# A change to a kernel

A Trainium2 kernel in raw Bass. Each change is traced through the code before it is run; then its result is given, and at the end why.

## The inputs

From the reference program:

~~~python
kernel_name = 'mk_flamingo_gated_d2_seqx_r8_9a874c'
~~~

The reference program's inputs, by name, type and shape:

~~~text
x: float32 [16, 64, 256]
ctx_512: float32 [16, 64, 64]
g_xattn: float32 [2]
g_ffn: float32 [2]
L0_ffn_wq_gate: int32 [704, 256]
L0_ffn_s_gate: float32 [704]
L0_ffn_wq_up: int32 [704, 256]
L0_ffn_s_up: float32 [704]
L0_ffn_wq_down: int32 [256, 704]
L0_ffn_s_down: float32 [256]
L1_xattn_Wc: float32 [256, 256]
L1_xattn_bc: float32 [256]
L1_ffn_gate_w: float32 [32, 256]
L1_ffn_w_gate_proj: float32 [32, 96, 256]
L1_ffn_w_up_proj: float32 [32, 96, 256]
L1_ffn_w_down_proj: float32 [32, 256, 96]
~~~

## The kernel

This version passes the check below. Parts that the changes do not touch are left out, as marked.

~~~python
from contextlib import ExitStack
import concourse.bass as bass
from concourse import mybir
ALU = mybir.AluOpType
ACT = mybir.ActivationFunctionType
AX = mybir.AxisListType
F32 = mybir.dt.float32
F32R = mybir.dt.float32r
I32 = mybir.dt.int32
P = 128
DM = 256
KC = DM // P
TT = 8
TOK = TT * P
HT = TT // 2
BATCH = 16
SEQ = 64
KEYS = 64
G = 4
BLK = 512
EXPERTS = 32
INNER = 96
TOPK = 8
EPQ = 4
CPQ = EPQ * INNER // P
QUADS = EXPERTS // EPQ
WPACK = 3 * DM
EPS = 1e-5
ZERO_POINT = 128.0
HIDDEN = 704
F0 = (HIDDEN + P - 1) // P
MC = EXPERTS * INNER // P
NEG = -3.0e38
VW = 72
VPAD = 80
RING = 3
SLOTS = 6
WRAW = 3
QP = 4
QT = TT // QP
QTOK = TOK // QP
PASS = tuple((q * F0, (q + 1) * F0) for q in range(QP)) + tuple((QP * F0 + h * MC, QP * F0 + (h + 1) * MC)
                                                              for h in range(2))
MOE0 = QP * F0
STEPS = MOE0 + 2 * MC
LOADS = F0 + 2 * MC
GB, UB, MASK = 0, 1, 7
DB = ((2, 2),) * QP + ((2, 3), (4, 5))
SB, PB, VB, MB = 4, 5, 6, 7
SB2 = 3
BACK = ((2, 3, 2, 3), (2, 3, 6, 0))
TWO = 12
X_TWO = 2
ALONE = 15
BESIDE = {0: (((0, 15),), ((0, 16),)), 1: (((0, 17),), ()), 2: (((0, 18),), ((0, 19),)), 3: (((0, 20),), ()),
# ... lines 56 to 63 left out
START = {14: 0, 27: 1}
ROUTED = (22, 44)
BACK_AT = {7: 0, 13: 1, 19: 2, 25: 3}
PREP = 3
LAG = {"y": (4, 5), "project": (5, 6), "residual": (6, 7), "apply": (7, 8), "turn": (7, 9), "split": (8, 10),
       "logits": (8, 10)}
def due(stage, h, i):
    t, odd = divmod(i - LAG[stage][h], 2)
    return [] if odd or not 0 <= t < HT else [h * HT + t]
def beside(s, place):
    return BESIDE[s][place] if s in BESIDE else ()
def pass_of(s):
    return next(p for p, (a, b) in enumerate(PASS) if a <= s < b)
def first(s):
    return s == PASS[pass_of(s)][0]
def last(s):
    return s + 1 == PASS[pass_of(s)][1]
def tokens(p):
    return slice(p * QTOK, (p + 1) * QTOK) if p < QP else slice((p - QP) * BLK, (p - QP + 1) * BLK)
def tiles(p):
    return range(p * QT, (p + 1) * QT) if p < QP else range((p - QP) * HT, (p - QP + 1) * HT)
def backs(p):
    return p * QT if p < QP else TT + (p - QP) * HT
def width(s):
    return QTOK if s < MOE0 else BLK
def quad(s):
    return (s - PASS[pass_of(s)][0]) // CPQ
class Chain:
    def __init__(self, eng, sem):
        self.eng, self.sem, self.n = eng, sem, 0
    def mark(self, ins):
        ins.then_inc(self.sem, 1)
        self.n += 1
        return self.n
    def wait(self, value=None):
        self.eng.wait_ge(self.sem, self.n if value is None else value)
    def link(self, ins):
        self.mark(ins)
        self.wait()
class Attention:
    def __init__(self, layer, kv_heads, vbd, sb, sem):
        self.layer, self.hk = layer, kv_heads
        self.d = DM // G // kv_heads
        self.ns = kv_heads * KEYS
        self.npair = kv_heads // 2
        self.units = 4 if layer == 0 else 2
# ... lines 110 to 127 left out
        self.scored = sem(n + "scored")
# ... lines 129 to 146 left out
        self.chain = sem(n + "chain")
    def tile(self, n):
        return n // self.units
    def values_of(self, pair, b):
        at = (pair * BATCH + b) * VW
        return self.vbd[:, at:at + VW]
    def diagonal(self, half, start, step, n):
        size = BATCH * VW
        return self.vbd[half, start:start + self.npair * (size + step)].rearrange(
            "p (j r) -> p j r", r=size + step)[:, :, 0:size].rearrange("p j (b w) -> p j b w", w=VW)[:, :, :, 0:n]
    def part(self, n):
        u = n % self.units
        return (u // 2, [u % 2]) if self.layer == 0 else (u, [0, 1])
    def doubled(self, n):
        return self.layer == 0 and n < TWO
    def p_before(self, n):
        return n - 2 if self.layer == 0 and n <= TWO else n - 1
    def s_before(self, n):
        return n - 2 if self.layer == 0 else n - 1
    def s_bank(self, n):
        return SB2 if self.layer == 0 and n % 2 else SB
    def p_bank(self, n):
        return GB if self.doubled(n) and n % 2 else PB
    def v_bank(self, q):
        return UB if self.layer == 0 and 2 * q < TWO and q % 2 else VB
    def v_before(self, q):
        return q - 2 if self.layer == 0 and 2 * q <= TWO else q - 1
    def x_bank(self, t):
        if self.layer == 0:
            return DB[0][0] if t < X_TWO else MB
        return MB if t < HT else SB
    def m_bank(self, t):
        if self.layer == 0:
            return MB
        return SB2 if t < HT else PB
# ... lines 182 to 201 left out
class Route:
    def __init__(self, sem):
        self.gw_split = sem("r_gw_split")
        self.logits_done = sem("r_logits_done")
        self.d_ready = sem("r_d_ready")
        self.e_ready = sem("r_e_ready")
        self.w_ready = sem("r_w_ready")
        self.wt_done = sem("r_wt_done")
        self.wt_hi = sem("r_wt_hi")
        self.wt_lo = sem("r_wt_lo")
        self.sel_loaded = sem("r_sel_loaded")
        self.sel_ready = sem("r_sel_ready")
        self.spread_done = sem("r_spread_done")
        self.chain = sem("r_chain")
def build(nc, x_in, ctx_t, ctx_in, g_xattn, g_ffn, w0, s_gate, s_up, s_down, wc_t, bc, gate_t, w1, ident_in,
          kmask0, kmask1, sel_in, out):
    with ExitStack() as stack:
        def sb(name, shape, dt=F32):
            return stack.enter_context(nc.sbuf_tensor(name, shape, dt))
        def sem(name):
            return stack.enter_context(nc.semaphore(name))
        kbd = sb("kbd", [P, RING, 2, 2, 512], F32R)
        vbd0 = sb("vbd0", [P, 4 * BATCH * VW + VPAD])
        vbd1 = sb("vbd1", [P, 2 * BATCH * VW + VPAD])
        A = [Attention(0, 8, vbd0, sb, sem), Attention(1, 4, vbd1, sb, sem)]
        F = Feed(sem)
        R = Route(sem)
        x = sb("x", [P, TT, DM])
        ident = sb("ident", [P, P])
        ctx_k = sb("ctx_k", [P, BATCH, KEYS])
        kh = sb("kh", [P, BATCH, KEYS], F32R)
        kl = sb("kl", [P, BATCH, KEYS])
        ctx_v = sb("ctx_v", [P, BATCH, 64])
        tg = sb("tg", [P, 4])
        sg = sb("sg", [P, F0])
        su = sb("su", [P, F0])
        sgh = sb("sgh", [P, F0])
        suh = sb("suh", [P, F0])
        sd = sb("sd", [P, KC])
        sdt = sb("sdt", [P, KC])
        wc = sb("wc", [P, KC, DM])
        bcb = sb("bcb", [P, DM])
        gw = sb("gw", [P, KC, EXPERTS])
        gwh = sb("gwh", [P, KC, EXPERTS], F32R)
        gwl = sb("gwl", [P, KC, EXPERTS], F32R)
        neghalf = sb("neghalf", [P, TT])
        one = sb("one", [P, 1])
# ... lines 249 to 276 left out
        wl = sb("wl", [P, SLOTS, WPACK], F32R)
        s_t = sb("s_t", [P, 2, BLK])
        t_t = sb("t_t", [P, 2, BLK])
        h_t = sb("h_t", [P, 2, BLK])
        hh = sb("hh", [P, 2, BLK], F32R)
        hl = sb("hl", [P, 2, BLK], F32R)
        ot = sb("ot", [P, KC, BLK])
        lg = sb("lg", [P, HT, EXPERTS])
        rep = sb("rep", [P, HT, EXPERTS])
        ew = sb("ew", [P, HT, EXPERTS])
        top = sb("top", [P, HT, TOPK])
        esum = sb("esum", [P, HT])
        sel_raw = ot[0:2 * EXPERTS].rearrange("p k n -> p (k n)")
        sel = sb("sel", [2 * EXPERTS, QUADS * P], F32R)
        wts = sb("wts", [2 * EXPERTS, 2, BLK], F32R)
        bank = [stack.enter_context(nc.psum_tensor(f"bank{i}", [P, 512], F32)) for i in range(8)]
        x_loaded = [sem("x_loaded0"), sem("x_loaded1")]
        k_loaded = [sem("k_loaded0"), sem("k_loaded1")]
        m_loaded = sem("m_loaded")
        v_loaded = sem("v_loaded")
        i_loaded = sem("i_loaded")
        g_loaded = sem("g_loaded")
        w_const = sem("w_const")
        neg_ready = sem("neg_ready")
        tanh_ready = sem("tanh_ready")
        kh_ready = sem("kh_ready")
        kl_ready = sem("kl_ready")
        v_zeroed = [sem("v_zeroed0"), sem("v_zeroed1")]
        k0_ready = sem("k0_ready")
        bcb_ready = sem("bcb_ready")
        scales_ready = sem("scales_ready")
        suh_ready = sem("suh_ready")
        sdt_ready = sem("sdt_ready")
        stored = sem("stored")
        block = stack.enter_context(nc.Block())
        def keys(ops, a, t, r, ready):
            b = slice(2 * t, 2 * t + 2)
            shape = [P, 2, a.hk, KEYS]
            part = kh[:].bitcast(F32) if r == 0 else kl[:]
            slot = (a.layer * TT + t) % RING
            return ops.tensor_tensor(kbd[:, slot, r, :, 0:a.ns].rearrange("p b (h t) -> p b h t", t=KEYS),
                                     part[:, b, :].unsqueeze(2).to_broadcast(shape),
                                     a.kmask[:].unsqueeze(1).unsqueeze(3).to_broadcast(shape), ALU.mult
                                     ).then_inc(ready, 1)
        def value_ones(eng, ops, a):
            for e in range(2):
                ops.memset(a.diagonal(slice(64 * e, 64 * e + 64), 64 + e, 2, 1), 1.0).then_inc(a.ones_ready, 1)
                eng.wait_ge(a.ones_ready, e + 1)
        @block.sync
        def _(sp):
            x_v = x_in.rearrange("(t p) d -> p t d", p=P)
            out_v = out.rearrange("(t p) d -> p t d", p=P)
            kt = ctx_t.rearrange("p (b t) -> p b t", t=KEYS)
            sp.dma_start(x[:, 0:2, :], x_v[:, 0:2, :]).then_inc(x_loaded[0], 16)
            for half in range(2):
                sp.dma_start(ctx_k[64 * half:64 * half + 64, 0:4], kt[:, 0:4]).then_inc(k_loaded[0], 16)
            sp.dma_start(A[0].kmask[:], kmask0).then_inc(m_loaded, 16)
            sp.dma_start(ident[:], ident_in).then_inc(i_loaded, 16)
            for half in range(2):
                sp.dma_start(ctx_k[64 * half:64 * half + 64, 4:BATCH], kt[:, 4:BATCH]).then_inc(k_loaded[1], 16)
            sp.dma_start(x[:, 2:TT, :], x_v[:, 2:TT, :]).then_inc(x_loaded[1], 16)
            for dst, src in ((tg[:, 0:2], g_xattn), (tg[:, 2:4], g_ffn)):
                sp.dma_start(dst, src.rearrange("(a n) -> a n", a=1).to_broadcast([P, 2])).then_inc(g_loaded, 16)
            for half in range(2):
                sp.dma_start(ctx_v[64 * half:64 * half + 64], ctx_in.rearrange("b t d -> t b d")
                             ).then_inc(v_loaded, 16)
            def load(i):
                if i >= WRAW:
                    sp.wait_ge(F.wf_ready if i - WRAW < F0 else F.w_split, i - WRAW + 1)
                dst, src = (wrawi, w0[i:i + 1]) if i < F0 else (wraw, w1[(i - F0) % MC:(i - F0) % MC + 1])
                sp.dma_start(dst[:, i % WRAW, :], src.rearrange("a p n -> (a p) n")).then_inc(F.w_loaded[i % WRAW], 16)
            for i in range(2):
                load(i)
            for dst, src in ((sg[:], s_gate), (su[:], s_up), (sd[:], s_down),
                             (wc[:], wc_t.rearrange("(k p) n -> p k n", p=P)),
                             (bcb[:], bc.rearrange("(a n) -> a n", a=1).to_broadcast([P, DM])),
                             (gw[:], gate_t.rearrange("(k p) n -> p k n", p=P)), (A[1].kmask[:], kmask1)):
                sp.dma_start(dst, src).then_inc(w_const, 16)
            sp.dma_start(sel_raw, sel_in).then_inc(R.sel_loaded, 16)
            def store(t0, t1):
                for t in range(t0, t1):
                    sp.wait_ge(F.x_done, TT + t + 1)
                    sp.dma_start(out_v[:, t, :], x[:, t, :]).then_inc(stored, 16)
            for i in range(2, LOADS):
                if i == LOADS - MC + 12:
                    store(0, HT)
                load(i)
            store(HT, TT)
            sp.wait_ge(stored, 16 * TT)
        @block.gpsimd
        def _(pool):
            ops = nc.gpsimd
            def power(a, t0, t1):
                pool.wait_ge(a.var_ready, t1)
                ops.tensor_scalar(ve[:, t0:t1].unsqueeze(2), mv[:, t0:t1, 1:2], EPS, None, ALU.add
                                  ).then_inc(a.eps_ready, t1 - t0)
                pool.wait_ge(a.eps_ready, t1)
                ops.tensor_tensor(rstd[:, t0:t1], ve[:, t0:t1], neghalf[:, 0:t1 - t0], ALU.pow
                                  ).then_inc(a.pow_ready, t1 - t0)
                pool.wait_ge(a.pow_ready, t1)
                for t in range(t0, t1):
                    ops.tensor_scalar(nmr[:, t:t + 1], mv[:, t, 0:1], rstd[:, t:t + 1], -1.0, ALU.mult, ALU.mult
                                      ).then_inc(a.rstd_ready, 1)
            def power2(a, t):
                pool.wait_ge(a.var2_ready, t + 1)
                if t:
                    pool.wait_ge(a.xm_ready, t)
                elif a.layer == 1:
                    pool.wait_ge(A[0].xm_ready, TT)
                ops.tensor_scalar(ve2[:], mv2[:, 1:2], EPS, None, ALU.add).then_inc(a.eps2_ready, 1)
                pool.wait_ge(a.eps2_ready, t + 1)
                ops.tensor_tensor(rstd2[:], ve2[:], neghalf[:, 0:1], ALU.pow).then_inc(a.pow2_ready, 1)
                pool.wait_ge(a.pow2_ready, t + 1)
                ops.tensor_scalar(nmr2[:], mv2[:, 0:1], rstd2[:], -1.0, ALU.mult, ALU.mult
                                  ).then_inc(a.rstd2_ready, 1)
            def q_split(a, t):
                src = xn[:].rearrange("p (g d) -> p g d", g=G)
                pool.wait_ge(a.xn_ready, t + 1)
                if t:
                    pool.wait_ge(a.q_transposed, t)
                elif a.layer == 1:
                    pool.wait_ge(A[0].q_transposed, TT)
                ops.tensor_tensor(qs[:, :, 0, :], src, one[:].unsqueeze(2).to_broadcast([P, G, 64]), ALU.mult
                                  ).then_inc(a.qh_ready, 1)
                pool.wait_ge(a.qh_ready, t + 1)
                ops.tensor_tensor(qs[:, :, 1, :], src, qs[:, :, 0, :].bitcast(F32), ALU.subtract
                                  ).then_inc(a.q_split, 1)
            def key_part(a, t, r):
                if a.layer == 1 and t == 0 and r == 0:
                    pool.wait_ge(w_const, 16 * 7)
                old = a.layer * TT + t - RING
                if old >= TT:
                    pool.wait_ge(A[1].scored, A[1].units * (old - TT + 1))
                elif old >= 0:
                    pool.wait_ge(A[0].scored, A[0].units * (old + 1))
                keys(ops, a, t, r, a.k_ready)
            def w_low(i):
                src = wf[:, i % 2, :] if i < F0 else wraw[:, i % WRAW, :]
                pool.wait_ge(F.wh_ready, i + 1)
                slot = (i if i < F0 else i - F0) % SLOTS
                ops.tensor_tensor(wl[:, slot, :], src, wh[:, slot, :].bitcast(F32), ALU.subtract
                                  ).then_inc(F.w_split, 1)
            def tick0(n):
                a, (t, u) = A[0], divmod(n, 4)
                if u == 0 and t + 2 < TT:
                    key_part(a, t + 2, 0)
                if n == 3:
                    pool.wait_ge(kh_ready, 2)
                    ops.tensor_tensor(kl[:, 8:BATCH], ctx_k[:, 8:BATCH], kh[:, 8:BATCH].bitcast(F32), ALU.subtract
                                      ).then_inc(kl_ready, 1)
                if u == 1 and t + 2 < TT:
                    power(a, t + 2, t + 3)
                    if n == 9:
                        pool.wait_ge(kl_ready, 3)
                    key_part(a, t + 2, 1)
                if u == 2 and 0 <= t - 1 < TT:
                    pool.wait_ge(a.y_done, 2 * t)
                    ops.tensor_tensor(x[:, t - 1, :], x[:, t - 1, :], yt[:, (t - 1) % 2, :], ALU.add).then_inc(a.x_done, 1)
                if u == 3 and 0 <= t - 1 < TT:
                    power2(a, t - 1)
# ... lines 437 to 441 left out
                if n == 12:
                    pool.wait_ge(scales_ready, 1)
                    ops.tensor_tensor(suh[:], sgh[:], su[:], ALU.mult).then_inc(suh_ready, 1)
                if n >= 4 and (n - 4) % 3 == 0 and (n - 4) // 3 < F0:
                    w_low((n - 4) // 3)
            def tick1(h, i):
# ... lines 448 to 460 left out
            def tick(k, n):
                tick0(n) if k == 0 else tick1(k - 1, n)
# ... lines 463 to 465 left out
            ops.memset(neghalf[:], -0.5).then_inc(neg_ready, 1)
            pool.wait_ge(kh_ready, 1)
            ops.tensor_tensor(kl[:, 0:4], ctx_k[:, 0:4], kh[:, 0:4].bitcast(F32), ALU.subtract).then_inc(kl_ready, 1)
            pool.wait_ge(neg_ready, 2)
            power(A[0], 0, 2)
            q_split(A[0], 0)
            q_split(A[0], 1)
            pool.wait_ge(kl_ready, 1)
            pool.wait_ge(m_loaded, 16)
            for r in range(2):
                key_part(A[0], 1, r)
            pool.wait_ge(v_zeroed[0], 2)
            value_ones(pool, ops, A[0])
            pool.wait_ge(kh_ready, 2)
            ops.tensor_tensor(kl[:, 4:8], ctx_k[:, 4:8], kh[:, 4:8].bitcast(F32), ALU.subtract).then_inc(kl_ready, 1)
            pool.wait_ge(kl_ready, 2)
            for n in range(ALONE + 1):
                tick0(n)
            for s in range(STEPS):
# ... lines 485 to 488 left out
                m = s - MOE0 + PREP - 1
                if 0 <= m < 2 * MC:
                    pool.wait_ge(F.h_split, s)
                    w_low(F0 + m)
                for k, n in beside(s, 1):
                    tick(k, n + 1)
                if s == 6:
                    ops.memset(vbd1[:], 0.0).then_inc(v_zeroed[1], 1)
                    pool.wait_ge(v_zeroed[1], 1)
                    value_ones(pool, ops, A[1])
                if s + 2 in START:
                    pool.wait_ge(bcb_ready, 1)
                    t = START[s + 2] * HT
                    power(A[1], t, t + 2)
                    q_split(A[1], t)
                if s + 1 in START:
                    t = START[s + 1] * HT
                    power(A[1], t + 2, t + 4)
                    q_split(A[1], t + 1)
        @block.scalar
        def _(act):
            def copy(dst, src, scale=1.0):
                return nc.scalar.activation(dst, src, ACT.Copy, scale=scale)
            def values(a):
                act.wait_ge(v_zeroed[a.layer], 2 - a.layer)
                for e in range(2):
                    half = slice(64 * e, 64 * e + 64)
                    copy(a.diagonal(half, e * a.d, 2 * a.d, a.d),
                         ctx_v[half].rearrange("p b (j r) -> p j b r", r=2 * a.d)[:, :, :, e * a.d:(e + 1) * a.d],
                         tg[half, 0:1] if a.layer == 0 else 1.0).then_inc(a.v_ready, 1)
            def q_copy(a, t):
                act.wait_ge(a.q_transposed, t + 1)
                if t >= 2:
                    act.wait_ge(a.scored, a.units * (t - 1))
                elif a.layer == 1:
                    act.wait_ge(A[0].scored, A[0].total)
                copy(qt[:, t % 2], bank[a.m_bank(t)][:].rearrange("p (g b s) -> p b g s", b=2, s=SEQ)
                     ).then_inc(a.q_ready, 1)
            def layer_norm(a, t):
                act.wait_ge(a.rstd_ready, t + 1)
                if t:
                    act.wait_ge(a.q_split, t)
                elif a.layer == 1:
                    act.wait_ge(A[0].q_split, TT)
                nc.scalar.activation(xn[:].rearrange("p (g h d) -> p h g d", g=G, d=a.d),
                                     x[:, t, :].rearrange("p (h g d) -> p h g d", g=G, d=a.d), ACT.Identity,
                                     bias=nmr[:, t:t + 1], scale=rstd[:, t:t + 1]).then_inc(a.xn_ready, 1)
            def next_apply(a, t):
                act.wait_ge(a.rstd2_ready, t + 1)
                if t:
                    act.wait_ge(a.xt_done, t)
                elif a.layer == 1:
                    act.wait_ge(A[0].xt_done, TT)
                nc.scalar.activation(xm[:], x[:, t, :], ACT.Identity, bias=nmr2[:], scale=rstd2[:]
                                     ).then_inc(a.xm_ready, 1)
            def scales():
                act.wait_ge(w_const, 16 * 7)
                act.wait_ge(tanh_ready, 1)
                copy(sgh[:], sg[:], 0.5).then_inc(scales_ready, 1)
                copy(sdt[:], sd[:], tg[:, 2:3]).then_inc(sdt_ready, 1)
                copy(bcb[:], bcb[:], tg[:, 1:2]).then_inc(bcb_ready, 1)
            def exp(a, n):
                act.wait_ge(a.sub_done, n + 1)
                if n >= 2:
                    act.wait_ge(a.pt_done, n - 1)
                elif a.layer == 1:
                    act.wait_ge(A[0].pt_done, A[0].total)
                nc.scalar.activation(pt[:, n % 2, :], dt_[:, n % 2, :], ACT.Exp, scale=a.scale).then_inc(a.p_ready, 1)
            def pt_copy(a, n):
                act.wait_ge(a.pt_done, n + 1)
                if n >= 2:
                    act.wait_ge(a.av_done, n - 1)
                elif a.layer == 1:
                    act.wait_ge(A[0].av_done, A[0].total)
                for j in (0, 2):
                    copy(pts[:, n % 2, j:j + 2, :], bank[a.p_bank(n)][:, j * P:(j + 2) * P].rearrange(
                        "p (j c) -> p j c", c=P)).then_inc(a.pts_ready, 1)
            def yt_copy(t):
                a = A[1]
                act.wait_ge(a.yt_done, t + 1)
                if t:
                    act.wait_ge(a.proj_done, t)
                copy(yts[:], bank[a.m_bank(t)][:, 0:DM].rearrange("p (k c) -> p k c", c=P)).then_inc(a.yts_ready, 1)
            def x_high(a, t):
                act.wait_ge(a.xt_done, t + 1)
                if a.layer == 1:
                    act.wait_ge(F.u_done, PASS[t // QT][1])
                copy(xh[:, :, t * P:(t + 1) * P], bank[a.x_bank(t)][:, 0:DM].rearrange("p (k c) -> p k c", c=P)
                     ).then_inc(a.xh_ready, 1)
            def w_float(i):
                act.wait_ge(F.w_loaded[i % WRAW], 16 * (i // WRAW + 1))
                if i >= 2:
                    act.wait_ge(F.w_split, i - 1)
                nc.scalar.activation(wf[:, i % 2, :], wrawi[:, i % WRAW, :], ACT.Copy, bias=-ZERO_POINT
                                     ).then_inc(F.wf_ready, 1)
            def w_high(i):
                if i < F0:
                    act.wait_ge(F.wf_ready, i + 1)
                    src, slot = wf[:, i % 2, :], i
                else:
                    act.wait_ge(F.w_loaded[i % WRAW], 16 * (i // WRAW + 1))
                    act.wait_ge(F.dn_done, i + 1)
                    src, slot = wraw[:, i % WRAW, :], (i - F0) % SLOTS
                copy(wh[:, slot, :], src).then_inc(F.wh_ready, 1)
            def tick0(n):
                a, (t, u) = A[0], divmod(n, 4)
# ... lines 595 to 612 left out
                if n == 12:
                    act.wait_ge(R.sel_loaded, 16)
                    copy(sel[:], sel_raw).then_inc(R.sel_ready, 1)
                if n == 27:
                    values(A[1])
# ... lines 618 to 633 left out
            def tick(k, n):
                tick0(n) if k == 0 else tick1(k - 1, n)
            def gate(s):
                c, w = s % F0, width(s)
                act.wait_ge(F.g_done, s + 1)
                if s >= 2:
                    act.wait_ge(F.sg_done, s - 1)
                nc.scalar.activation(s_t[:, s % 2, 0:w], bank[GB][:, 0:w], ACT.Tanh,
                                     scale=sgh[:, c:c + 1] if s < MOE0 else 0.5).then_inc(F.s_ready, 1)
            def round_h(s):
                w = width(s)
                if s < MOE0:
                    act.wait_ge(F.m_done, s + 1)
                else:
                    act.wait_ge(F.h_full, s - MOE0 + 1)
                if s >= 2:
                    act.wait_ge(F.dn_done, s - 1)
                copy(hh[:, s % 2, 0:w], h_t[:, s % 2, 0:w]).then_inc(F.hh_ready, 1)
            def take_out(p):
                act.wait_ge(F.dn_done, PASS[p][1])
                if p:
                    act.wait_ge(F.back_done, backs(p))
                if p < QP:
                    act.wait_ge(R.sel_ready, 1)
                    act.wait_ge(sdt_ready, 1)
                    for h in range(KC):
                        copy(ot[:, h, 0:QTOK], bank[DB[p][h]][:, h * QTOK:(h + 1) * QTOK], sdt[:, h:h + 1]
                             ).then_inc(F.ot_act, 1)
                else:
                    copy(ot[:, 0, :], bank[DB[p][0]][:], tg[:, 3:4]).then_inc(F.ot_act, 1)
            def route_exp(h):
                act.wait_ge(R.d_ready, h + 1)
                nc.scalar.activation(ew[:], ew[:], ACT.Exp).then_inc(R.e_ready, 1)
            def route_high(h):
                act.wait_ge(R.wt_done, h + 1)
                copy(wts[0:EXPERTS, h, :], bank[PB][0:EXPERTS, :]).then_inc(R.wt_hi, 1)
            act.wait_ge(k_loaded[0], 32)
            copy(kh[:, 0:4], ctx_k[:, 0:4]).then_inc(kh_ready, 1)
            layer_norm(A[0], 0)
            layer_norm(A[0], 1)
            q_copy(A[0], 0)
            act.wait_ge(g_loaded, 32)
# ... lines 676 to 680 left out
            act.wait_ge(k_loaded[1], 32)
            copy(kh[:, 4:BATCH], ctx_k[:, 4:BATCH]).then_inc(kh_ready, 1)
            for n in range(1, ALONE + 1):
                tick0(n)
# ... lines 685 to 710 left out
        def _(dve):
            ops = nc.vector
            chains = [Chain(dve, a.chain) for a in A]
            routing = Chain(dve, R.chain)
            def ln_stats(a, t0, t1):
                c = chains[a.layer]
                for t in range(t0, t1):
                    done = c.mark(ops.bn_stats(stats[:, t, :], x[:, t, :]))
                c.wait(done)
                for t in range(t0, t1):
                    ops.bn_aggr(mv[:, t, :], stats[:, t, :]).then_inc(a.var_ready, 1)
            def maximum(a, n):
                dve.wait_ge(a.scored, n + 1)
                s = bank[a.s_bank(n)][:].rearrange("p (h t) -> p h t", t=KEYS)
                return chains[a.layer].mark(ops.reduce_max(mx[:, n % 2, :], s, AX.X))
            def shift(a, n, done):
                chains[a.layer].wait(done)
                if n >= 2:
                    dve.wait_ge(a.p_ready, n - 1)
                elif a.layer == 1:
                    dve.wait_ge(A[0].p_ready, A[0].total)
                ops.tensor_tensor(dt_[:, n % 2, :].rearrange("p (h t) -> p h t", t=KEYS),
                                  bank[a.s_bank(n)][:].rearrange("p (h t) -> p h t", t=KEYS),
                                  mx[:, n % 2, :].unsqueeze(2).to_broadcast([P, 8, KEYS]), ALU.subtract
                                  ).then_inc(a.sub_done, 1)
            def normalise(a, t, b2):
                c, q = chains[a.layer], 2 * t + b2
                dve.wait_ge(a.av_done, a.units // 2 * (q + 1))
                o = bank[a.v_bank(q)][:, 0:2 * P].rearrange("p (i c) -> p i c", c=P)
                rs = rc[:, b2, 0:2 * a.hk].rearrange("p (i h) -> p i h", i=2)
                c.link(ops.reciprocal(rs, o[:, :, 64:64 + a.hk]))
                if b2 == 0 and t >= 2:
                    dve.wait_ge(a.x_done if a.layer == 0 else a.yt_done, t - 1)
                elif b2 == 0 and a.layer == 1:
                    dve.wait_ge(A[0].x_done, TT - 1 + t)
                for g2 in range(2):
                    pi, po = slice(64 * g2, 64 * g2 + 64), slice(64 * b2, 64 * b2 + 64)
                    done = ops.tensor_tensor(
                        yt[po, t % 2].rearrange("p (h i g d) -> p i h g d", h=a.hk, i=2, g=2)[:, :, :, g2, :],
                        o[pi, :, 0:64].rearrange("p i (h d) -> p i h d", d=a.d),
                        rs[pi].unsqueeze(3).to_broadcast([64, 2, a.hk, a.d]), ALU.mult)
                done.then_inc(a.y_done, 1)
            def residual(t):
                a = A[1]
                dve.wait_ge(a.xb_ready, t + 1)
                dve.wait_ge(a.proj_done, t + 1)
                ops.scalar_tensor_tensor(x[:, t, :], bank[a.m_bank(t)][:, 0:DM], tg[:, 1:2], xb[:, t % 2, :],
                                         ALU.mult, ALU.add).then_inc(a.x_done, 1)
            def next_stats(a, t):
                c = chains[a.layer]
                dve.wait_ge(a.x_done, t + 1)
                c.link(ops.bn_stats(stats2[:], x[:, t, :]))
                if t:
                    dve.wait_ge(a.rstd2_ready, t)
                elif a.layer == 1:
                    dve.wait_ge(A[0].rstd2_ready, TT)
                ops.bn_aggr(mv2[:], stats2[:]).then_inc(a.var2_ready, 1)
            def x_low(a, t):
                dve.wait_ge(a.xh_ready, t + 1)
                tok = slice(t * P, (t + 1) * P)
                ops.tensor_tensor(xl[:, :, tok], bank[a.x_bank(t)][:, 0:DM].rearrange("p (k c) -> p k c", c=P),
                                  xh[:, :, tok].bitcast(F32), ALU.subtract).then_inc(a.xl_ready, 1)
            def tick0(n):
                a, (t, u) = A[0], divmod(n, 4)
                if n < a.total:
                    done = maximum(a, n)
                if n < TWO:
                    shift(a, n, done)
                if u == 0 and 0 <= t - 1 < TT:
                    normalise(a, t - 1, 0)
                if u == 1 and t + 2 < TT:
                    if t == 0:
                        dve.wait_ge(x_loaded[1], 16)
                    ln_stats(a, t + 2, t + 3)
                if u == 2 and 0 <= t - 1 < TT:
                    normalise(a, t - 1, 1)
                if u == 2 and 0 <= t - 2 < TT:
                    x_low(a, t - 2)
                if u == 3 and 0 <= t - 1 < TT:
                    next_stats(a, t - 1)
# ... lines 791 to 810 left out
            def tick(k, n):
                tick0(n) if k == 0 else tick1(k - 1, n)
            def gate(s):
                k, w = s % 2, width(s)
                dve.wait_ge(F.s_ready, s + 1)
                ops.scalar_tensor_tensor(t_t[:, k, 0:w], s_t[:, k, 0:w], 1.0, bank[GB][:, 0:w], ALU.add, ALU.mult
                                         ).then_inc(F.sg_done, 1)
            def multiply(s):
                k, w = s % 2, width(s)
                dve.wait_ge(F.u_done, s + 1)
                dve.wait_ge(F.sg_done, s + 1)
                if s < MOE0:
                    c = s % F0
                    dve.wait_ge(suh_ready, 1)
                    ops.scalar_tensor_tensor(h_t[:, k, 0:w], bank[UB][:, 0:w], suh[:, c:c + 1], t_t[:, k, 0:w],
                                             ALU.mult, ALU.mult).then_inc(F.m_done, 1)
                else:
                    ops.tensor_tensor(t_t[:, k, :], bank[UB][:], t_t[:, k, :], ALU.mult).then_inc(F.m_done, 1)
            def weigh(s):
                k = s % 2
                dve.wait_ge(F.m_done, s + 1)
                dve.wait_ge(R.spread_done, (pass_of(s) - QP) * QUADS + quad(s) + 1)
                ops.tensor_tensor(h_t[:, k, :], bank[MASK][:], t_t[:, k, :], ALU.mult).then_inc(F.h_full, 1)
            def split_h(s):
                k, w = s % 2, width(s)
                dve.wait_ge(F.hh_ready, s + 1)
                ops.tensor_tensor(hl[:, k, 0:w], h_t[:, k, 0:w], hh[:, k, 0:w].bitcast(F32), ALU.subtract
                                  ).then_inc(F.h_split, 1)
            def take_out(p):
                dve.wait_ge(F.dn_done, PASS[p][1])
                dve.wait_ge(F.back_done, backs(p))
                ops.tensor_scalar(ot[:, 1, :], bank[DB[p][1]][:], tg[:, 3:4], None, ALU.mult).then_inc(F.ot_dve, 1)
            def add_quarter(p):
                t0, t1 = p * QT, (p + 1) * QT
                dve.wait_ge(F.back_done, t1)
                ops.tensor_tensor(x[:, t0:t1, :], bank[DB[p][0]][:].rearrange("p (t d) -> p t d", d=DM),
                                  x[:, t0:t1, :], ALU.add).then_inc(F.x_done, QT)
            def add_tile(p, t):
                tile = tiles(p)[t]
                dve.wait_ge(F.back_done, backs(p) + t + 1)
                ops.tensor_tensor(x[:, tile, :], bank[BACK[p - QP][t]][:, 0:DM], x[:, tile, :], ALU.add).then_inc(F.x_done, 1)
            def route(h):
                dve.wait_ge(R.logits_done, h + 1)
# ... lines 854 to 866 left out
            def route_norm(h):
                dve.wait_ge(R.e_ready, h + 1)
                routing.link(ops.tensor_tensor(ew[:], ew[:], rep[:], ALU.mult))
                routing.link(ops.reduce_sum(esum[:], ew[:], AX.X))
                routing.link(ops.reciprocal(esum[:], esum[:]))
                ops.scalar_tensor_tensor(ew[:], ew[:], 0.5, esum[:].unsqueeze(2).to_broadcast([P, HT, EXPERTS]),
                                         ALU.mult, ALU.mult).then_inc(R.w_ready, 1)
            def route_low(h):
                dve.wait_ge(R.wt_hi, h + 1)
                ops.tensor_tensor(wts[EXPERTS:2 * EXPERTS, h, :], bank[PB][0:EXPERTS, :],
                                  wts[0:EXPERTS, h, :].bitcast(F32), ALU.subtract).then_inc(R.wt_lo, 1)
            ops.memset(vbd0[:, 0:4 * BATCH * VW // 2], 0.0).then_inc(v_zeroed[0], 1)
            dve.wait_ge(x_loaded[0], 16)
            ln_stats(A[0], 0, 2)
            dve.wait_ge(m_loaded, 16)
            dve.wait_ge(kh_ready, 1)
            keys(ops, A[0], 0, 0, k0_ready)
            dve.wait_ge(kl_ready, 1)
            keys(ops, A[0], 0, 1, k0_ready)
            for n in range(ALONE + 1):
# ... lines 887 to 920 left out
        def _(pe):
# ... lines 922 to 932 left out
                    done = nc.tensor.transpose(bank[a.m_bank(t)][:, g * P:(g + 1) * P],
                                               qs[:, g, :, :].rearrange("p r d -> p (r d)").bitcast(F32), ident[:])
                done.then_inc(a.q_transposed, 1)
            def scores(a, n):
                t = a.tile(n)
                if n % a.units == 0:
                    if a.layer == 0:
                        pe.wait_ge(a.k_ready if t else k0_ready, 2 * t if t else 2)
                    else:
                        pe.wait_ge(a.k_ready, 2 * (t + 1))
                    pe.wait_ge(a.q_ready, t + 1)
                if a.s_before(n) >= 0:
                    pe.wait_ge(a.sub_done, a.s_before(n) + 1)
                elif a.layer == 1:
                    pe.wait_ge(A[0].sub_done, A[0].total)
                b2, gps = a.part(n)
                slot = (a.layer * TT + t) % RING
                for i, gp in enumerate(gps):
                    for r in range(2):
                        done = nc.tensor.matmul(bank[a.s_bank(n)][:, i * a.ns:(i + 1) * a.ns],
                                                qt[:, t % 2, b2, 2 * gp:2 * gp + 2, :].rearrange("p g s -> p (g s)"),
                                                kbd[:, slot, r, b2, 0:a.ns], start=(r == 0), stop=(r == 1))
                done.then_inc(a.scored, 1)
            def p_transposes(a, n):
                pe.wait_ge(a.p_ready, n + 1)
                if a.p_before(n) >= 0:
                    pe.wait_ge(a.pts_ready, 2 * (a.p_before(n) + 1))
                elif a.layer == 1:
                    pe.wait_ge(A[0].pts_ready, 2 * A[0].total)
                if a.layer == 1 and n >= 2 * HT:
                    t, u = divmod(n, 2)
                    if u == 0 and t + 1 < TT:
                        pe.wait_ge(a.q_ready, t + 2)
                    if u == 0 and t - 3 >= HT:
                        pe.wait_ge(a.x_done, t - 2)
                    if u == 1 and t - 2 >= HT:
                        pe.wait_ge(a.yts_ready, t - 1)
                for j in range(4):
                    done = nc.tensor.transpose(bank[a.p_bank(n)][:, j * P:(j + 1) * P],
                                               pt[:, n % 2, j * P:(j + 1) * P], ident[:])
                done.then_inc(a.pt_done, 1)
            def values(a, n):
                b2, gps = a.part(n)
                t = a.tile(n)
# ... lines 977 to 991 left out
            def y_transposes(t):
                a = A[1]
                pe.wait_ge(a.y_done, 2 * (t + 1))
                if t % HT:
                    pe.wait_ge(a.x_done, t)
                pe.wait_ge(a.q_ready, (t // HT + 1) * HT)
                if t >= HT:
                    pe.wait_ge(a.pts_ready, 2 * min(2 * t + 5, a.total))
                for k in range(KC):
                    done = nc.tensor.transpose(bank[a.m_bank(t)][:, k * P:(k + 1) * P], yt[:, t % 2, k * P:(k + 1) * P],
                                               ident[:])
                done.then_inc(a.yt_done, 1)
            def project(t):
                a = A[1]
                pe.wait_ge(a.yts_ready, t + 1)
                if t >= HT:
                    pe.wait_ge(a.pts_ready, 2 * min(2 * t + 6, a.total))
                for k in range(KC):
                    done = nc.tensor.matmul(bank[a.m_bank(t)][:, 0:DM], yts[:, k, :], wc[:, k, :], start=(k == 0),
                                            stop=(k == KC - 1))
                done.then_inc(a.proj_done, 1)
# ... lines 1013 to 1044 left out
            def tick0(n):
                a, (t, u) = A[0], divmod(n, 4)
                if u == 2 and t + 1 < TT:
                    q_transposes(a, t + 1)
                if u == 1 and 0 <= t - 2 < TT:
                    x_transposes(a, t - 2)
                if n + 1 < a.total:
                    scores(a, n + 1)
                if 0 <= n - 2 < a.total:
                    values(a, n - 2)
                if n < a.total:
                    p_transposes(a, n)
# ... lines 1057 to 1078 left out
            def tick(k, n):
                tick0(n) if k == 0 else tick1(k - 1, n)
            def product(o, w_sl, slot, rh, rl, first, stop, reopened=False):
                nc.tensor.matmul(o, wh[:, slot, w_sl], rh, start=first, stop=False, skip_group_check=reopened)
                nc.tensor.matmul(o, wh[:, slot, w_sl], rl, start=False, stop=False, skip_group_check=reopened)
                return nc.tensor.matmul(o, wl[:, slot, w_sl], rh, start=False, stop=stop, skip_group_check=reopened)
            def slot_of(s):
                return (s % F0 if s < MOE0 else s - MOE0) % SLOTS
            def gate(s):
# ... lines 1088 to 1090 left out
                elif s >= MOE0:
                    pe.wait_ge(F.w_split, s - MOE0 + F0 + 1)
                if first(s):
                    pe.wait_ge(A[p // QP].xl_ready, (p + 1) * QT if p < QP else (p - QP + 1) * HT)
# ... lines 1095 to 1103 left out
            def up(s):
                if s == 0:
                    pe.wait_ge(A[0].y_done, TWO // 2)
                else:
                    pe.wait_ge(F.m_done, s)
                tok = tokens(pass_of(s))
                for h in range(KC):
                    done = product(bank[UB][:, 0:width(s)], slice(DM + h * P, DM + (h + 1) * P), slot_of(s),
                                   xh[:, h, tok], xl[:, h, tok], h == 0, h == KC - 1)
                done.then_inc(F.u_done, 1)
# ... lines 1114 to 1131 left out
            def back_quarter(p):
                pe.wait_ge(F.ot_act, KC * (p + 1))
                for t in range(QT):
                    for h in range(KC):
                        done = nc.tensor.transpose(bank[DB[p][0]][:, t * DM + h * P:t * DM + (h + 1) * P],
                                                   ot[:, h, t * P:(t + 1) * P], ident[:])
                done.then_inc(F.back_done, QT)
            def back_tile(p, t):
                pe.wait_ge(F.ot_act, KC * QP + p - QP + 1)
                pe.wait_ge(F.ot_dve, p - QP + 1)
                if t >= 2 or p > QP:
                    pe.wait_ge(F.x_done, backs(p) + t - 1 if p == QP else backs(p))
                for h in range(KC):
                    done = nc.tensor.transpose(bank[BACK[p - QP][t]][:, h * P:(h + 1) * P], ot[:, h, t * P:(t + 1) * P],
                                               ident[:])
                done.then_inc(F.back_done, 1)
            def route_transposes(h):
                pe.wait_ge(R.w_ready, h + 1)
                for t in range(HT):
                    done = nc.tensor.transpose(bank[PB][0:EXPERTS, t * P:(t + 1) * P], ew[:, t, :], ident[:])
                done.then_inc(R.wt_done, 1)
            def spread(s):
                h = pass_of(s) - QP
                if quad(s) == 0:
                    pe.wait_ge(R.sel_ready, 1)
                    pe.wait_ge(R.wt_lo, h + 1)
                if s > MOE0:
                    pe.wait_ge(F.h_full, s - MOE0)
                nc.tensor.matmul(bank[MASK][:], sel[:, quad(s) * P:(quad(s) + 1) * P], wts[:, h, :], start=True,
                                 stop=True).then_inc(R.spread_done, 1)
            pe.wait_ge(i_loaded, 16)
            q_transposes(A[0], 0)
# ... lines 1164 to 1188 left out
def kernel(x, ctx_512, g_xattn, g_ffn, L0_ffn_wq_gate, L0_ffn_s_gate, L0_ffn_wq_up, L0_ffn_s_up, L0_ffn_wq_down,
# ... lines 1190 to 1195 left out
    A = np.asarray
    def halves(rows, n):
        return rows.reshape(n, P, KC, P).transpose(0, 3, 2, 1).reshape(n, P, DM)
    def own_rows(heads):
        return np.tile(np.repeat(np.eye(heads, dtype=np.float32), 64 // heads, axis=0), (2, 1))
    pad = F0 * P - HIDDEN
# ... lines 1202 to 1207 left out
    def rows(w):
        return w.reshape(EXPERTS // EPQ, EPQ, CPQ, 32, DM).transpose(0, 2, 1, 3, 4).reshape(MC * P, DM)
# ... lines 1210 to 1212 left out
    ins = {
# ... lines 1214 to 1223 left out
        "bc": A(L1_xattn_bc),
        "gate_t": A(L1_ffn_gate_w).T,
        "w1": w1,
        "ident_in": np.eye(P, dtype=np.float32),
        "kmask0": own_rows(8),
        "kmask1": own_rows(4),
        "sel_in": np.tile(np.repeat(np.eye(EXPERTS, dtype=np.float32), 32, axis=1), (2, 1)),
    }
    nc = bacc.Bacc("TRN2", target_bir_lowering=False, num_devices=1)
    arrays, args = {}, []
    for name, a in ins.items():
        a = np.ascontiguousarray(a)
        arrays[name] = a
        args.append(nc.dram_tensor(name, a.shape, mb.dt.from_np(a.dtype), kind="ExternalInput").ap())
    args.append(nc.dram_tensor("out", (TOK, DM), F32, kind="ExternalOutput").ap())
    build(nc, *args)
    r = run(nc, [arrays], core_ids=[0])
    return r.results[0]["out"].reshape(BATCH, SEQ, DM)
~~~

## The check

Each version is built for the chip and then run in the instruction-level simulator with its race detector on. The run must end, and the outputs must be finite and agree with the reference within bounds. A version can fail by a data race, a semaphore race, a deadlock, NaN or inf, wrong values, a read of memory that it has not written, or a refusal by the build. The simulator fills memory that was never written with NaN and refuses most reads of bytes that still belong to an earlier tile. The race detector takes semaphore waits and drains, with what follows from them, as order. Queue order serves between TensorE's matmuls and transposes, except in the row-tile case below; on another engine it does not order a compute instruction's write after an earlier compute instruction's read, whatever the distance. It also counts as data races, when nothing orders them, two engines on one PSUM bank and 32-partition quadrant, reads included; two matmuls from different row tiles of one tiling mode into one bank and quadrant; and two Pool instructions in which different Q7 cores both read or both write the same 16 partitions, the cores being counted from each operand's start partition. A wait on an engine's compute instruction covers its earlier compute instructions. Most reads of SBUF or PSUM bytes last written under another tensor's name are refused, padding included.

## Change 1, to the kernel above

~~~diff
--- before.py
+++ after.py
@@ -209,6 +209,7 @@
         self.wt_done = sem("r_wt_done")
         self.wt_hi = sem("r_wt_hi")
         self.wt_lo = sem("r_wt_lo")
+        self.wt_zero = sem("r_wt_zero")
         self.sel_loaded = sem("r_sel_loaded")
         self.sel_ready = sem("r_sel_ready")
         self.spread_done = sem("r_spread_done")
@@ -286,9 +287,9 @@
         ew = sb("ew", [P, HT, EXPERTS])
         top = sb("top", [P, HT, TOPK])
         esum = sb("esum", [P, HT])
-        sel_raw = ot[0:2 * EXPERTS].rearrange("p k n -> p (k n)")
-        sel = sb("sel", [2 * EXPERTS, QUADS * P], F32R)
-        wts = sb("wts", [2 * EXPERTS, 2, BLK], F32R)
+        sel_raw = ot[:].rearrange("p k n -> p (k n)")
+        sel = sb("sel", [P, QUADS * P], F32R)
+        wts = sb("wts", [P, 2, BLK], F32R)
         bank = [stack.enter_context(nc.psum_tensor(f"bank{i}", [P, 512], F32)) for i in range(8)]
         x_loaded = [sem("x_loaded0"), sem("x_loaded1")]
         k_loaded = [sem("k_loaded0"), sem("k_loaded1")]
@@ -424,8 +425,9 @@
                     pool.wait_ge(kh_ready, 2)
                     ops.tensor_tensor(kl[:, 8:BATCH], ctx_k[:, 8:BATCH], kh[:, 8:BATCH].bitcast(F32), ALU.subtract
                                       ).then_inc(kl_ready, 1)
+                if u == 1 and t % 2 == 0 and t + 2 < TT:
+                    power(a, t + 2, t + 4)
                 if u == 1 and t + 2 < TT:
-                    power(a, t + 2, t + 3)
                     if n == 9:
                         pool.wait_ge(kl_ready, 3)
                     key_part(a, t + 2, 1)
@@ -492,6 +494,8 @@
                     w_low(F0 + m)
                 for k, n in beside(s, 1):
                     tick(k, n + 1)
+                if s == 4:
+                    ops.memset(wts[2 * EXPERTS:P].bitcast(F32), 0.0).then_inc(R.wt_zero, 1)
                 if s == 6:
                     ops.memset(vbd1[:], 0.0).then_inc(v_zeroed[1], 1)
                     pool.wait_ge(v_zeroed[1], 1)
@@ -778,10 +782,10 @@
                     shift(a, n, done)
                 if u == 0 and 0 <= t - 1 < TT:
                     normalise(a, t - 1, 0)
-                if u == 1 and t + 2 < TT:
+                if u == 1 and t % 2 == 0 and t + 2 < TT:
                     if t == 0:
                         dve.wait_ge(x_loaded[1], 16)
-                    ln_stats(a, t + 2, t + 3)
+                    ln_stats(a, t + 2, t + 4)
                 if u == 2 and 0 <= t - 1 < TT:
                     normalise(a, t - 1, 1)
                 if u == 2 and 0 <= t - 2 < TT:
@@ -1154,6 +1158,7 @@
                 h = pass_of(s) - QP
                 if quad(s) == 0:
                     pe.wait_ge(R.sel_ready, 1)
+                    pe.wait_ge(R.wt_zero, 1)
                     pe.wait_ge(R.wt_lo, h + 1)
                 if s > MOE0:
                     pe.wait_ge(F.h_full, s - MOE0)
@@ -1227,7 +1232,8 @@
         "ident_in": np.eye(P, dtype=np.float32),
         "kmask0": own_rows(8),
         "kmask1": own_rows(4),
-        "sel_in": np.tile(np.repeat(np.eye(EXPERTS, dtype=np.float32), 32, axis=1), (2, 1)),
+        "sel_in": np.pad(np.tile(np.repeat(np.eye(EXPERTS, dtype=np.float32), 32, axis=1), (2, 1)),
+                         ((0, P - 2 * EXPERTS), (0, 0))),
     }
     nc = bacc.Bacc("TRN2", target_bir_lowering=False, num_devices=1)
     arrays, args = {}, []
~~~

### Trace

1. Hunks in order.
- New semaphore `R.wt_zero`.
- `sel_raw` becomes all 128 partitions of `ot`; `sel` becomes [128, 1024] F32R; `wts` becomes [128, 2, 512] F32R.
- Pool `tick0`: `power(a, t + 2, t + 4)` on even t only; touches `ve`, `mv`, `rstd`, `nmr`, `var_ready`, `eps_ready`, `pow_ready`, `rstd_ready`. The `key_part` call stays on every t.
- Pool step s == 4: memset of `wts[64:128]` viewed as F32, increments `wt_zero`.
- DVE `tick0`: `ln_stats(a, t + 2, t + 4)` on even t only; touches `stats`, `mv`, `x`, `chains[0]`, `var_ready`.
- PE `spread`: waits `wt_zero >= 1` when `quad(s) == 0`.
- Host: `sel_in` padded with zero rows from 64 to 128 partitions.

2. Shapes and space. `ot` is [128, 2, 512], so `sel_raw` is [128, 1024]. `sel_in` is `eye(32)` repeated 32 along axis 1 and tiled twice, [64, 1024], padded by 64 rows to [128, 1024]. `QUADS * P` = 8 × 128 = 1024. All three agree. The free sizes of `sel` (4 KiB) and `wts` (4 KiB) per partition are unchanged, so no growth in bytes per partition arises.

3. Does the wider load into `ot` race or leave unwritten bytes? `sp.dma_start(sel_raw, sel_in).then_inc(R.sel_loaded, 16)` now writes all of `ot`. ScalarE does `act.wait_ge(R.sel_loaded, 16)` and then `copy(sel[:], sel_raw).then_inc(R.sel_ready, 1)`, reading under the name `ot` and writing all 128 partitions of `sel`. The later writer of `ot`, `take_out(p)` for p < QP, has `act.wait_ge(R.sel_ready, 1)` before its copies. The DVE write `ot[:, 1, :]` waits `F.back_done >= backs(p)` = 8 or more. That count follows `back_quarter`, which waits `F.ot_act`, which follows the `sel_ready` wait. Partitions 64 to 127 are covered by the same waits as 0 to 63.

4. Who writes `wts` before `spread` reads `wts[:, h, :]`? Partitions 0 to 31 come from `route_high`, 32 to 63 from `route_low`, and 64 to 127 from the new memset, for both h, under the name `wts`. `spread` first runs at s = MOE0 = 24, where quad(24) = 0, and it waits `sel_ready >= 1`, `wt_zero >= 1`, `wt_lo >= 1`. `wt_lo` follows `wt_hi` through `dve.wait_ge(R.wt_hi, h + 1)`. At s = 48 the waits repeat with `wt_lo >= 2`. `wt_zero` has one increment and the only value waited on is 1, so no other increment can meet it.

5. Can the `wt_zero` wait hang? The Pool issues the memset in step 4. What it waits on before that belongs to ticks and steps up to 4. `w_low(F0 + m)` needs m = s − 24 + 2 ≥ 0, which starts at s = 22. None of the printed Pool waits before step 4 depends on PE step 24, so no cycle forms.

6. Value of the wider matmul. The contraction grows from 64 to 128 rows. Rows 64 to 127 multiply a zero in `sel` by a zero in `wts`, so the sum is unchanged and no NaN fill enters. `start=True, stop=True` into `bank[MASK]` is untouched.

7. Pool neighbours of the memset. It has no read operand and writes partitions 64 to 127 of `wts` only. Counted from its start partition, core 0 serves partitions 64 to 79, whereas in a 128-partition Pool instruction core 4 writes those partitions. The check counts a race when different cores both write the same 16 partitions. Whether that means the same bytes or any tensor is the question. The memset's bytes in `wts` are touched by no other Pool instruction, and ScalarE and DVE write only partitions 0 to 63 of `wts`, so on the same-memory reading nothing conflicts. Neighbours such as `key_part` write `kbd`, and the next memset writes `vbd1`. The Trainium skill, GPSIMD Engine Reference, states the hazard as an instruction touching data that a different core wrote in the preceding instruction. No Pool instruction reads `wts`.

8. Legality of the memset. The operand is SBUF, starts at partition 64, spans 64 partitions and is written as F32. The matmul then reads those bytes as F32R, while the other writers of `wts` write F32R directly. Whether the build refuses an F32-written region read as F32R, the Trainium skill does not say. This remains a residual risk and not a finding.

9. `var_ready` counts. The prologue `ln_stats(A[0], 0, 2)` gives 2. Tick n = 1 (t = 0) covers tiles 2 and 3 and gives 4. Tick n = 9 (t = 2) covers tiles 4 and 5 and gives 6. Tick n = 17 (t = 4) covers tiles 6 and 7 and gives 8. At t = 6, `t + 2 < TT` is false. The largest index is 7 < TT. Inside `ln_stats`, `c.wait(done)` waits for the last `bn_stats`, which covers the earlier one before `bn_aggr` reads `stats`.

10. `power` counts. At n = 1 it waits `var_ready >= 4`, takes `eps_ready` from 2 to 4, waits 4, takes `pow_ready` to 4, waits 4, and then two increments take `rstd_ready` to 3 and 4. Tick n = 9 reaches 6 and n = 17 reaches 8. Each wait value is the exact total after the increment, and no wait lands inside a step of 2. `neghalf[:, 0:2]` fits [128, 8]. `layer_norm(a, t)` waits `rstd_ready >= t + 1`, still one increment per tile in tile order.

11. Deadlock from the new pairing? Pool and DVE use the same condition at the same tick. Tile t + 2 is done at the tick where it was done before, and tile t + 3 four ticks earlier. `ln_stats` waits only on its own chain and `x_loaded[1]`. No count arrives later than before, and `power` waits on a DVE tick of the same n as before.

12. Earlier read of `x`. `bn_stats` of tile 3 at n = 1 needs tiles 2 to 7, loaded under `x_loaded[1]`. `dve.wait_ge(x_loaded[1], 16)` still stands at t == 0, ahead of the call. The next write to tile 3 is the Pool add at n = 18, after `pool.wait_ge(a.var_ready, 4)` at n = 1 and `pool.wait_ge(a.y_done, 8)`. Tile 7 is read at n = 17 and written at n = 34, after `var_ready >= 8`. Columns of `stats`, `mv`, `ve`, `rstd` and `nmr` are per tile, so the second tile of a pair overwrites nothing live.

13. Chain counts. The marks on `chains[0]` are counted by the `Chain` object at trace time. Moving two marks into one tick keeps `done` from `maximum` valid, because `shift` waits on a value that later marks only exceed.

14. The ScalarE `tick0`, `tick1`, the allocations of `stats` and `mv`, and the step loops are left out. The verdict rests on the printed lines.

15. Weighing. The paired statistics keep every semaphore total and only move work earlier. The padded matmul adds zero rows that both have writers. The riskiest new access is the `spread` matmul reading `wts[64:128]`, closed by `pe.wait_ge(R.wt_zero, 1)`. Smaller risks remain in the F32 memset of an F32R tensor and in the core counting for the offset Pool memset. The version is expected to pass.

Verdict before the run: it passes the check (chance of passing: 80 in 100).

### Result

The version failed with a data race.

~~~text
RaceCondition: Serialization hazard (Pool instruction with Q7 core 4 writing SBUF partitions 64-79 then Pool instruction with Q7 core 0 writing SBUF partitions 64-79): the earlier instruction is Pool instruction #81 and engine Pool is only synchronized with Pool instructions through #76 when the current instruction issues; two Q7 cores both reading, or both writing, the same 16 SBUF partitions at the same time can corrupt data and hang the Pool engine (seen on trn2 hardware). Make the Pool engine wait for the earlier instruction's completion before it issues the current one.
Earlier instruction:
I-351 :  PL TensorTensor wait:S[a0_y_done]>=10 out=[dt.float32@x_set+1024:[[2048, 128], [1, 256]]] in=[dt.float32@x_set+1024:[[2048, 128], [1, 256]], dt.float32@yt_set:[[512, 128], [1, 256]]] op=AluOpType.add  update:S[a0_x_done]++1
Current instruction:
I-352 :  PL Memset out=[dt.float32@wts_set+65536:[[1024, 64], [1, 1024]]] mode=Const constant=0  update:S[r_wt_zero]++1
~~~

## Trying a fix

The message names two writes of SBUF partitions 64-79, not two writes of one tensor. The current instruction, I-352, is the new memset of `wts[2 * EXPERTS:P]`. Its operand starts at partition 64, so core 0 serves 64-79. The earlier one, I-351 or Pool #81, is the 128-partition add into `x` waiting `a0_y_done` >= 10, which is t = 5, tile 4; core 4 serves 64-79 there. Pool is synchronized only through #76. Step 7 computed these cores but wrongly required shared bytes. The repair can align the cores, or have Pool wait or drain before and after the memset, since the next full-height write would clash too. A full-height memset aligns them without self-waits; rows 0 to 63 then need it ordered before `route_high`. At s == 6 `value_ones` already has its waits.

~~~diff
--- before.py
+++ after.py
@@ -496,5 +496,5 @@
                     tick(k, n + 1)
                 if s == 4:
-                    ops.memset(wts[2 * EXPERTS:P].bitcast(F32), 0.0).then_inc(R.wt_zero, 1)
+                    ops.memset(wts[:].bitcast(F32), 0.0).then_inc(R.wt_zero, 1)
                 if s == 6:
                     ops.memset(vbd1[:], 0.0).then_inc(v_zeroed[1], 1)
@@ -670,4 +670,5 @@
                 nc.scalar.activation(ew[:], ew[:], ACT.Exp).then_inc(R.e_ready, 1)
             def route_high(h):
+                act.wait_ge(R.wt_zero, 1)
                 act.wait_ge(R.wt_done, h + 1)
                 copy(wts[0:EXPERTS, h, :], bank[PB][0:EXPERTS, :]).then_inc(R.wt_hi, 1)
~~~

Starting at partition 0, the memset gives core 4 partitions 64-79, as in the add, and full-height successors match too. It now also writes rows 0 to 63. ScalarE waits `wt_zero` before filling rows 0 to 31, and DVE follows through `wt_hi`. The single increment comes at s == 4, well before routing, so no cycle is visible. Space is unchanged. The F32 write read as F32R and left-out Pool lines remain the risks, both modest. Chance of passing: 85 in 100.

The patched version passed the check.

The run confirms that the full-height memset and the new ScalarE wait pass together; neither was tested alone, and the patched version was not run on a chip. The patch cures the core mismatch and keeps the whole change. It gives up the memset's independence from rows 0 to 63: `route_high` now waits for it. The TensorE wait on `wt_zero` is left redundant, since `wt_lo` follows `wt_hi`, which follows the ScalarE wait. No other printed place needs mending; that the left-out Pool lines near the memset bring no new mismatch rests on the run alone.

## Why change 1 failed

The rule comes from the check and the message: two Pool instructions in which different cores write the same 16 partitions race unless Pool waits for the earlier one or an explicit drain of Pool stands between them, even where the tensors differ.

Before the change `wts` had no rows above 63 and no Pool writer. The printed Pool writes that start at partition 64 are those of `value_ones`, and each stands between waits.

The message reports that such a pair can corrupt data and hang the Pool engine, as seen on trn2.

The trace in hindsight. Step 7 held the deciding numbers, then closed the matter with "on the same-memory reading nothing conflicts". The check's wording names only "the same 16 partitions".

The kernel itself showed the practice. `value_ones` also memsets from partition 64. The wait `eng.wait_ge(a.ones_ready, e + 1)` after each memset fences that one on both sides. The new memset had no wait between it and the add in front, and the printed lines put none directly after it.

Step 7 also gave the skill's warning as one about touching data, where the page speaks of a Pool instruction that reads partitions a different core wrote. It named `key_part` among the neighbours but not the instruction in front, the add into `x`. The `BESIDE` entry that places that add is left out, but any unfinished full-width Pool write would clash alike.

Step 15 therefore ranked the `spread` read above the real fault. The build refusal feared in step 8 did not occur, and the patched version keeps the F32 view. The counts in steps 9, 10 and 12 recount correctly.

To carry over. When a change adds a Pool instruction, count its cores from the start partition of each operand and compare them by partition with the Pool instructions that no wait separates from it, whatever the tensor. Where different cores would both write, or both read, the same 16 partitions, the check accepts it only with Pool waiting on completion, or an explicit drain of Pool, between the two; starting the operand where the operands of those instructions start removes the mismatch.
